# A change to a kernel

A Trainium2 kernel in raw Bass. Each change is traced through the code before it is run; then its result is given, and at the end why.

## The inputs

From the reference program:

~~~python
kernel_name = 'mk_adaln_d1_jaxref_r8_7c14a1'
~~~

The reference program's inputs, by name, type and shape:

~~~text
L0_attn_x: float32 [8, 512, 128]
L0_attn_A: float32 [64, 64]
L0_attn_Bw: float32 [64, 128]
L0_attn_Bb: float32 [64]
L0_attn_Cw: float32 [128, 64]
L0_attn_Cb: float32 [128]
L0_attn_Dw: float32 [128, 128]
L0_attn_Db: float32 [128]
L0_attn_W_ih: float32 [384, 128]
L0_attn_b_ih: float32 [384]
L0_attn_W_hh: float32 [384, 128]
L0_attn_b_hh: float32 [384]
L0_attn_proj_w: float32 [128, 128]
L0_attn_proj_b: float32 [128]
L0_attn_gate_w: float32 [2, 128]
L0_attn_gate_b: float32 [2]
L0_ffn_gate_w: float32 [8, 128]
L0_ffn_w1: float32 [8, 128, 512]
L0_ffn_b1: float32 [8, 512]
L0_ffn_w2: float32 [8, 512, 128]
L0_ffn_b2: float32 [8, 128]
L0_c: float32 [8, 128]
L0_wmod: float32 [128, 768]
~~~

## The kernel

This version passes the check below. Parts that the changes do not touch are left out, as marked.

~~~python
import concourse.bass as bass
from concourse import mybir
from contextlib import ExitStack
F32 = mybir.dt.float32
BF16 = mybir.dt.bfloat16
I32 = mybir.dt.int32
U32 = mybir.dt.uint32
ALU = mybir.AluOpType
ACT = mybir.ActivationFunctionType
AX = mybir.AxisListType
P = 128
B = 8
T = 16
NT = 32
SSM = 64
E = 8
FC = 4
EPS = 1e-5
BANK = 512
R_WIDE, N_WIDE, Z_WIDE, S_WIDE = 16, 32, 48, 128
HW = 64
KB = 3
W_HH, W_IH, W_B, W_DG = 0, 3 * P, 6 * P, 7 * P
W_PROJ = W_DG + P + 2
W_ROUTE = W_PROJ + P
W_MOD = W_ROUTE + E
W_ALL = W_MOD + 6 * P
BI_ALL = 2 * P + 2
CB_N, CB_IH, CB_HH = 0, 2, 5
CB_ALL = 8
C_ID, C_SCORE = 0, P
C_ALL = C_SCORE + E
Y_S, Y_G, Y_R = 0, P, P + 2
SEED_STEPS = 6
BIAS_STEPS = 9
SIZE = [6, 6, 6, 6, 5, 3]
NG = len(SIZE)
FIRST = [sum(SIZE[:k]) for k in range(NG)]
GMAX = max(SIZE)
SMAX = GMAX + E - 1
SLOT0 = [sum(SIZE[:k]) + k * (E - 1) for k in range(NG + 1)]
NSLOT = SLOT0[NG]
DISPATCH_STEPS = 10
PLACE_STEPS = 5
BLOCKS = -(-(E * GMAX + E - 1) // FC) * FC
NBUF = 4
RING = 12
W_EXP = 2 * FC * P + FC + P
BUSY_EARLY = (3, 4, 5, 6, 7, 9, 10, 14, 15)
BUSY_LATE = (1, 2, 3, 4, 5, 6, 7, 8, 9, 10, 14, 15)
LATE = 26
def group_of_tile(j):
    return max(k for k in range(NG) if FIRST[k] <= j)
def group_of_slot(n):
    return max(k for k in range(NG) if SLOT0[k] <= n)
def last_tile(k):
    return FIRST[k] + SIZE[k] - 1
def place_at(j, n):
    if n < 2:
        return (j + 2) * T - 1
    return (j + 2) * T + (n - 2 if j + 2 < NT else 0)
def dispatch_at(k, n):
    at = (last_tile(k) + 2) * T
    return at + (2 + n if at < NT * T else 1 + n // 3)
def scatter_at(j):
    return (j + 2) * T + (4 if j + 2 < NT else 0)
def rows_at(k):
    return dispatch_at(k, DISPATCH_STEPS - 1) + 1
# ... lines 69 to 81 left out
        for what in todo:
# ... lines 83 to 95 left out
PAIR_AT, X_AT, Y_AT = schedule()
Y_STEP = {n: u for u, n in Y_AT.items()}
# ... lines 98 to 111 left out
GATHER_AT, FINAL_AT = final_steps()
U_END = max(FINAL_AT.values()) + 4
def adaln_kernel(nc, x, silu_in, weights, ssm_weights, w1, b1, w2, b2, col_bias, bias_a, bias_b,
                 bias_const, const, out):
    ctx = ExitStack()
    with ctx:
        def sb(name, shape, dt=F32):
            return ctx.enter_context(nc.sbuf_tensor(name, shape, dt))
        def bank(name):
            return ctx.enter_context(nc.psum_tensor(name, [P, 512], F32))
        def sem(name):
            return ctx.enter_context(nc.semaphore(name))
        x_sb = sb("x_sb", [P, NT * P])
        w_sb = sb("w_sb", [P, W_ALL])
        ws_sb = sb("ws_sb", [P, 2 * P])
        w_all = sb("w_all", [P, E, W_EXP])
        wx = sb("wx", [P, NBUF, W_EXP])
        wx1, wx2 = wx[:, :, 0:FC * P], wx[:, :, FC * P:2 * FC * P]
        bx1, bx2 = wx[:, :, 2 * FC * P:2 * FC * P + FC], wx[:, :, 2 * FC * P + FC:W_EXP]
        cb_sb = sb("cb_sb", [P, CB_ALL])
        gate_bias = sb("gate_bias", [P, 3])
        r_seed = sb("r_seed", [P, P])
        n_seed = sb("n_seed", [P, 2 * P])
        zs_seed = sb("zs_seed", [P, 2 * P])
        const_sb = sb("const_sb", [P, C_ALL])
        ba_sb = sb("ba_sb", [KB, BI_ALL])
        bb_sb = sb("bb_sb", [KB, BI_ALL])
        bc_sb = sb("bc_sb", [KB, KB])
        part_f = sb("part_f", [KB, BI_ALL])
        part_b = sb("part_b", [KB, BI_ALL], BF16)
# ... lines 142 to 150 left out
        zeros = sb("zeros", [P, BANK])
# ... lines 152 to 166 left out
        h1T = sb("h1T", [P, 2, P])
# ... lines 168 to 188 left out
        before = sb("before", [P, P], BF16)
# ... lines 190 to 210 left out
        xs_sb = sb("xs_sb", [P, NBUF, P])
        xT = sb("xT", [P, 2, P])
        hid_a = sb("hid_a", [P, 2, P])
        hid_b = sb("hid_b", [P, 2, P])
        y_sb = sb("y_sb", [P, NBUF, P])
        yg = sb("yg", [P, 4, P])
        fin_g = sb("fin_g", [P, P])
        o_sb = sb("o_sb", [P, 2, P])
        nr_bank = [bank("nr_bank0"), bank("nr_bank1")]
        zs_bank = bank("zs_bank")
        hid_bank = [bank("hid_bank_a"), bank("hid_bank_b")]
        y_bank, x_bank = bank("y_bank"), bank("x_bank")
        work = bank("work")
        rows = [nc.dram_tensor(f"rows{g}", (BLOCKS * P, P), F32) for g in range(3)]
        c_loaded, s_loaded, m_loaded = sem("c_loaded"), sem("s_loaded"), sem("m_loaded")
        x0_loaded, w_loaded, x_loaded = sem("x0_loaded"), sem("w_loaded"), sem("x_loaded")
        bias_loaded = sem("bias_loaded")
        bias_step, ones_set, ws_cleared = sem("bias_step"), sem("ones_set"), sem("ws_cleared")
        ct_sig_done, ct_done, ct_ready = sem("ct_sig_done"), sem("ct_done"), sem("ct_ready")
        mod_filled, mod_copied, mod_step, mod_ready = (
            sem("mod_filled"), sem("mod_copied"), sem("mod_step"), sem("mod_ready"))
        s_ready, bank_filled, w_all_loaded = sem("s_ready"), sem("bank_filled"), sem("w_all_loaded")
        state_zeroed, zeros_set, ring_cleared = sem("state_zeroed"), sem("zeros_set"), sem("ring_cleared")
        h_hist_ready, s_hist_ready = sem("h_hist_ready"), sem("s_hist_ready")
        r_ready, z_ready, rn_ready, s_fac_ready = sem("r_ready"), sem("z_ready"), sem("rn_ready"), sem("s_fac_ready")
        sig_ready = sem("sig_ready")
        r_seeded, n_seeded, zs_seeded, seed_step = sem("r_seeded"), sem("n_seeded"), sem("zs_seeded"), sem("seed_step")
        pre_n_ready, hs_ready, tanh_ready, h_ready = (
            sem("pre_n_ready"), sem("hs_ready"), sem("tanh_ready"), sem("h_ready"))
        ve1_done, ve2_done, rs1_ready, rs2_ready = sem("ve1_done"), sem("ve2_done"), sem("rs1_ready"), sem("rs2_ready")
        ln1_step, h1_ready = sem("ln1_step"), sem("h1_ready")
        h1T_filled, h1T_ready = sem("h1T_filled"), sem("h1T_ready")
        y_filled, gates_ready, yr_ready, mix_ready = (
# ... lines 244 to 252 left out
        scattered, xs_loaded = [sem(f"scattered{g}") for g in range(3)], [sem(f"xs_loaded{b}") for b in range(NBUF)]
        wx_loaded = [sem(f"wx_loaded{b}") for b in range(NBUF)]
        y_stored = [sem(f"y_stored{b}") for b in range(NBUF)]
        yg_loaded = [sem(f"yg_loaded{b}") for b in range(4)]
        x_filled, xT_ready = sem("x_filled"), sem("xT_ready")
        w1a_ready, w1b_ready, relu_a_ready, relu_b_ready = (
            sem("w1a_ready"), sem("w1b_ready"), sem("relu_a_ready"), sem("relu_b_ready"))
        w2_done, y_ready, fin_step, o_ready, stored = (
            sem("w2_done"), sem("y_ready"), sem("fin_step"), sem("o_ready"),
            [sem("stored0"), sem("stored1")])
        def ge(eng, s, n):
            if n > 0:
                eng.wait_ge(s, n)
        def exists(tile):
            return 0 <= tile < NT
        def steps(step):
            for u in range(U_END):
                step(u, u // T, u // T % 2, u % T)
        def below(n, b, m):
            return len(range(b, n, m)) if n > b else 0
        def r_cols(q, t, width=B):
            return nr_bank[1 - q][:, 2 * P + t * B:2 * P + t * B + width]
        def n_pairs(q, t, width=B):
            return nr_bank[q][:, 2 * t * B:2 * (t * B + width)].rearrange("p (b k) -> p b k", k=2)
        def h_of(q, t, width=B):
            return h_ring[:, q, t, 0:3 * width].rearrange("p (b m) -> p b m", m=3)[:, :, 2]
        def z_cols(g, width=B):
            at = 2 * P + g % (2 * T) * B
            return zs_bank[:, at:min(at + width, 4 * P)]
        def s_cols(g, rows=P, width=B):
            at = g % (2 * T) * B
            return zs_bank[0:rows, at:at + width]
        def zs_tile(c):
            at = c % 2 * P
            return zs_bank[:, :].rearrange("p (g n) -> p g n", g=2)[:, :, at:at + P]
        mod_sa, mod_ca, mod_ga, mod_sb, mod_cb, mod_gb = (mod[:, k * P:(k + 1) * P] for k in range(6))
        ident = const_sb[:, C_ID:C_ID + P]
        ones_tok = ones_bf[0:KB, :]
        block = ctx.enter_context(nc.Block())
        @block.sync
        def _(eng):
# ... lines 294 to 296 left out
            eng.dma_start(const_sb[:, :], const[:, :]).then_inc(s_loaded, 16)
            eng.dma_start(w_sb[:, 0:W_MOD], weights[:, 0:W_MOD]).then_inc(w_loaded, 16)
            eng.wait_ge(ws_cleared, 1)
            eng.dma_start(ws_sb[0:SSM, 0:SSM], ssm_weights[:, 0:SSM]).then_inc(w_loaded, 16)
# ... lines 301 to 305 left out
            for part, at, n in ((w1, 0, FC * P), (w2, FC * P, FC * P), (b1, 2 * FC * P, FC), (b2, 2 * FC * P + FC, P)):
                eng.dma_start(w_all[:, :, at:at + n],
                              part[:, :].rearrange("p (e n) -> p e n", e=E)).then_inc(w_all_loaded, 16)
            eng.wait_ge(zeros_set, 1)
            def zero_rows(g):
                eng.dma_start(rows[g].ap().rearrange("(p s r) d -> p s (r d)", p=P, r=FC),
                              zeros[:, :].unsqueeze(1).to_broadcast([P, BLOCKS // FC, BANK])
                              ).then_inc(rows_zeroed[g], 16)
            def blocks(k):
                return rows[k % 3].ap().rearrange("(s p) d -> p s d", p=P)
            zero_rows(0)
            def load_expert(n):
# ... lines 318 to 323 left out
                e = eng.value_load(expert[0:1, k, s:s + 1], min_val=0, max_val=E - 1)
                eng.dma_start(wx[:, b:b + 1, :], w_all[:, bass.ds(e, 1), :]).then_inc(wx_loaded[b], 16)
                if s == 0:
                    eng.wait_ge(scattered[k % 3], 16 * sum(SIZE[i] for i in range(k % 3, k + 1, 3)))
                at = eng.value_load(place[0:1, k, s:s + 1], min_val=0, max_val=BLOCKS - 1)
                eng.dma_start(xs_sb[:, b:b + 1, :], blocks(k)[:, bass.ds(at, 1), :]).then_inc(xs_loaded[b], 16)
            def store_y(n):
                k, b = group_of_slot(n), n % NBUF
                s = n - SLOT0[k]
                ge(eng, y_ready, n + 1)
                at = eng.value_load(place[0:1, k, s:s + 1], min_val=0, max_val=BLOCKS - 1)
                eng.dma_start(blocks(k)[:, bass.ds(at, 1), :], y_sb[:, b:b + 1, :]).then_inc(y_stored[b], 16)
            load_at = {}
            for n in range(NSLOT):
# ... lines 338 to 342 left out
            def step(u, c, q, t):
                if t == 0 and c in (2, 6):
                    ge(eng, h_ready, u)
                    zero_rows(1 if c == 2 else 2)
                for n in load_at.get(u, []):
                    load_expert(n)
                if u - 1 in Y_AT:
                    store_y(Y_AT[u - 1])
                for j in range(NT):
                    if u == FINAL_AT[j] + 3:
                        ge(eng, o_ready, j + 1)
                        eng.dma_start(out[:, j * P:(j + 1) * P], o_sb[:, j % 2, :]).then_inc(stored[j % 2], 16)
# ... lines 355 to 358 left out
        def _(eng):
            eng.memset(zeros[:, :], 0.0).then_inc(zeros_set, 1)
            eng.memset(ws_sb[:, :], 0.0).then_inc(ws_cleared, 1)
            eng.memset(half[:, :], -0.5).then_inc(zeros_set, 1)
            eng.memset(eps[:, :], EPS).then_inc(zeros_set, 1)
            eng.memset(nhn[:, :, :, :], 0.0).then_inc(state_zeroed, 1)
            eng.memset(r_fac[:, :, :, 0], 0.0).then_inc(state_zeroed, 1)
            eng.memset(z_fac[:, :, :, 0], 0.0).then_inc(state_zeroed, 1)
            eng.memset(z_fac[:, :, :, 1], -1.0).then_inc(state_zeroed, 1)
            eng.memset(s_ring[:, 1, T - 1, :], 0.0).then_inc(state_zeroed, 1)
            eng.memset(s_ring[:, 0, :, :], 0.0).then_inc(state_zeroed, 1)
            nc.gpsimd.iota(order_i[:, :], [[1, P]], base=0, channel_multiplier=-1).then_inc(iota_set, 1)
            nc.gpsimd.iota(count_i[:, :], [[1, 16]], base=0, channel_multiplier=0).then_inc(iota_set, 1)
            nc.gpsimd.iota(block_i[:, :], [[P, E * GMAX]], base=0, channel_multiplier=0).then_inc(iota_set, 1)
            eng.wait_ge(zeros_set, 3)
            def rstd(j, mv, ve, rs, step, ve_done, ready):
                ge(eng, step, 3 * j + 2)
                ge(eng, ready, j)
                nc.gpsimd.tensor_tensor(ve[:, :], mv[:, 1:2], eps[:, :], ALU.add).then_inc(ve_done, 1)
                ge(eng, ve_done, j + 1)
                nc.gpsimd.tensor_tensor(rs[:, :], ve[:, :], half[:, :], ALU.pow).then_inc(ready, 1)
            def index(tensor, j):
                return bass.IndirectOffsetOnAxis(ap=tensor[:, j:j + 1], axis=0)
            def scatter(j):
                k = group_of_tile(j)
                if j == FIRST[k]:
                    eng.wait_ge(rows_zeroed[k % 3], 16)
                    if k >= 3:
                        for b in range(4):
                            ge(eng, yg_loaded[b], 16 * below(FIRST[k - 2], b, 4))
                eng.wait_ge(placed, PLACE_STEPS * (j + 1))
                nc.gpsimd.indirect_dma_start(rows[k % 3].ap(), index(pos, j),
                                             h2_ring[:, j % RING, :], None).then_inc(scattered[k % 3], 16)
            def gather(j):
                k = group_of_tile(j)
                for b in range(NBUF):
                    ge(eng, y_stored[b], 16 * below(SLOT0[k + 1], b, NBUF))
                ge(eng, o_ready, j - 3)
                nc.gpsimd.indirect_dma_start(yg[:, j % 4, :], None,
                                             rows[k % 3].ap(), index(pos, j)).then_inc(yg_loaded[j % 4], 16)
            rstd(0, mv1, ve1, rs1, ln1_step, ve1_done, rs1_ready)
            def step(u, c, q, t):
                if t == 0 and exists(c + 1):
                    rstd(c + 1, mv1, ve1, rs1, ln1_step, ve1_done, rs1_ready)
                if t == 6 and exists(c - 1):
                    rstd(c - 1, mv2, ve2, rs2, ln2_step, ve2_done, rs2_ready)
                for j in range(NT):
                    if u == scatter_at(j):
                        ge(eng, h_ready, min(u, NT * T))
                        scatter(j)
                    if u == GATHER_AT[j]:
                        ge(eng, h_ready, min(u, NT * T))
                        gather(j)
            steps(step)
        @block.scalar
        def _(eng):
            eng.dma_start(w_sb[:, W_MOD:], weights[:, W_MOD:]).then_inc(m_loaded, 16)
            eng.wait_ge(zeros_set, 1)
            def clear(ring, first, end, width):
                nc.scalar.copy(ring[:, 1, first:end, :], zeros[:, 0:width].unsqueeze(1).to_broadcast(
                    [P, end - first, width])).then_inc(ring_cleared, 1)
            clear(h_ring, 0, 8, 3 * HW)
            eng.wait_ge(c_loaded, 16)
# ... lines 422 to 424 left out
            for k in range(2):
# ... lines 426 to 428 left out
                nc.scalar.copy(mod[:, k * 3 * P:(k + 1) * 3 * P],
                               nr_bank[k][:, 0:3 * P]).then_inc(mod_copied, 1)
            def pre_transposed(j, q):
                ge(eng, h1T_filled, j + 1)
                nc.scalar.copy(h1T[:, q, :], work[:, 0:P]).then_inc(h1T_ready, 1)
            def seed_r(q):
                nc.scalar.copy(r_cols(q, 0, P), r_seed[:, :]).then_inc(r_seeded, 1)
            def seed_zs(q):
                nc.scalar.copy(zs_tile(q), zs_seed[:, :].rearrange("p (g n) -> p g n", g=2)).then_inc(zs_seeded, 1)
            def exponentials(j):
                ge(eng, ld_ready, j + 1)
                ge(eng, onehot_ready, j)
                nc.scalar.activation(sp[:, :], ld[:, :], ACT.Sigmoid).then_inc(sp_ready, 1)
                nc.scalar.activation(sn[:, :], ld[:, :], ACT.Sigmoid, scale=-1.0).then_inc(sp_ready, 1)
            def step(g, c, q, t):
                if 0 < g <= NT * T:
                    ge(eng, s_ready, g)
                    nc.scalar.activation(s_fac[0:SSM, 0, :], s_cols(g - 1, SSM), ACT.Copy)
                    nc.scalar.activation(s_fac[0:SSM, 1, :], s_cols(g - 1, SSM), ACT.Sigmoid).then_inc(s_fac_ready, 1)
                if exists(c):
                    ge(eng, r_ready, g + 1)
                    nc.scalar.activation(r_fac[:, t % 2, :, 1], r_cols(q, t),
                                         ACT.Sigmoid).then_inc(rn_ready, 1)
                    if t == 12 and exists(c - 1):
                        exponentials(c - 1)
                    ge(eng, z_ready, g + 1)
                    nc.scalar.activation(z_fac[:, t % 2, :, 2], z_cols(g), ACT.Sigmoid).then_inc(sig_ready, 1)
                    ge(eng, pre_n_ready, g + 1)
                    nc.scalar.activation(nhn[:, t % 2, :, 0:3:2],
                                         n_pairs(q, t)[:, :, 1:2].to_broadcast([P, B, 2]),
                                         ACT.Tanh).then_inc(tanh_ready, 1)
                    if t == 3 and exists(c + 1):
                        seed_r(1 - q)
                    if t == 5 and exists(c + 1):
                        ge(eng, hs_ready, g)
                        seed_zs(1 - q)
                elif t == 12 and exists(c - 1):
                    exponentials(c - 1)
                if exists(c - 1) and t == 0:
                    ge(eng, h_ready, c * T)
                    nc.scalar.copy(h_hist[:, :].rearrange("p (t b) -> p t b", b=B),
                                   h_ring[:, 1 - q, :, 0:3 * B].rearrange("p t (b m) -> p t b m", m=3)[:, :, :, 2]
                                   ).then_inc(h_hist_ready, 1)
                if exists(c - 1) and t == 1:
                    ge(eng, hs_ready, c * T)
                    nc.scalar.copy(s_hist[:, :].rearrange("p (t b) -> p t b", b=B),
                                   s_ring[:, 1 - q, :, 0:B]).then_inc(s_hist_ready, 1)
                if g in X_AT:
                    n = X_AT[g]
                    ge(eng, x_filled, n + 1)
                    nc.scalar.copy(xT[:, n % 2, :], x_bank[:, 0:P]).then_inc(xT_ready, 1)
                if PAIR_AT.get(g, " ")[0] in "AC":
                    kind, n = PAIR_AT[g]
                    h = kind == "C"
                    ge(eng, w1a_ready, 2 * n + h + 1)
                    nc.scalar.activation(hid_a[:, h, :], hid_bank[0][:, 0:P], ACT.Relu,
                                         bias=bx1[:, n % NBUF, 2 * h:2 * h + 1]).then_inc(relu_a_ready, 1)
                if exists(c + 1):
                    if t == 7:
                        pre_transposed(c + 1, 1 - q)
                j = c - 1
                if exists(j):
                    if t == 3:
                        ge(eng, y_filled, j + 1)
                        nc.scalar.activation(g_sb[:, :], work[:, Y_G:Y_G + 2], ACT.Sigmoid).then_inc(gates_ready, 1)
                        ge(eng, gates_ready, j + 1)
                        nc.scalar.activation(yr_sb[:, :], work[:, Y_R:Y_R + P], ACT.Copy,
                                             scale=g_sb[:, 1:2]).then_inc(yr_ready, 1)
                    if t == 9:
                        ge(eng, h2T_filled, j + 1)
                        nc.scalar.copy(h2T[:, 1 - q, :], work[:, 0:P]).then_inc(h2T_ready, 1)
            eng.wait_ge(seed_step, SEED_STEPS)
            eng.wait_ge(mod_copied, 2)
            seed_r(0)
            eng.wait_ge(bank_filled, 1)
            seed_zs(0)
            pre_transposed(0, 0)
            steps(step)
        @block.vector
        def _(eng):
            nc.vector.memset(h_ring[:, 1, T - 1, :], 0.0).then_inc(state_zeroed, 1)
            nc.vector.memset(h_ring[:, 0, :, :], 0.0).then_inc(state_zeroed, 1)
# ... lines 511 to 513 left out
            nc.vector.tensor_copy(ct_tok[:, :].rearrange("p (t b) -> p t b", b=B),
                                  ct_sig[:, :].unsqueeze(1).to_broadcast([P, T, B])).then_inc(ct_ready, 1)
            def layer_norm(j, st, mv, rs, xc, scale, shift, out, step, rs_ready, ready, part):
                xs = x_sb[:, j * P:(j + 1) * P]
                if part == 0:
# ... lines 519 to 526 left out
                if part == 3:
                    ge(eng, step, 3 * j + 3)
                    ge(eng, rs_ready, j + 1)
                    nc.vector.scalar_tensor_tensor(out=out, in0=xc[:, :], scalar=rs[:, 0:1], in1=shift,
                                                   op0=ALU.mult, op1=ALU.add).then_inc(ready, 1)
            def pre(j, part):
                if part == 3:
                    ge(eng, h1T_filled, j)
                layer_norm(j, st1, mv1, rs1, xc1, mod_ca, mod_sa, h1[:, :], ln1_step, rs1_ready, h1_ready, part)
            def post(j, part):
                if part == 3 and j >= RING:
                    k = group_of_tile(j - RING)
                    ge(eng, scattered[k % 3], 16 * sum(SIZE[i] for i in range(k % 3, k + 1, 3)))
                layer_norm(j, st2, mv2, rs2, xc2, mod_cb, mod_sb, h2_ring[:, j % RING, :], ln2_step, rs2_ready, h2_ready,
                           part)
# ... lines 542 to 545 left out
            eng.wait_ge(zeros_set, 1)
            nc.vector.tensor_tensor(gate_bias[:, :], cb_sb[:, CB_IH:CB_IH + 3], cb_sb[:, CB_HH:CB_HH + 3],
                                    ALU.add).then_inc(seed_step, 1)
            eng.wait_ge(seed_step, 1)
            nc.vector.tensor_scalar(r_seed[:, :], zeros[:, 0:P], gate_bias[:, 0:1], None, ALU.add).then_inc(seed_step, 1)
            seed_n = n_seed[:, :].rearrange("p (c k) -> p c k", k=2)
            for g in range(2):
                nc.vector.tensor_scalar(zs_seed[:, g * P:(g + 1) * P], zeros[:, 0:P], gate_bias[:, 2 - g:3 - g], None,
                                        ALU.add).then_inc(seed_step, 1)
                nc.vector.tensor_scalar(seed_n[:, :, g], zeros[:, 0:P], cb_sb[:, CB_N + g:CB_N + g + 1], None,
                                        ALU.add).then_inc(seed_step, 1)
            eng.wait_ge(seed_step, SEED_STEPS)
            eng.wait_ge(mod_copied, 1)
            nc.vector.tensor_scalar(mod_ca, mod_ca, 1.0, None, ALU.add).then_inc(mod_step, 1)
            eng.wait_ge(mod_step, 1)
            for part in range(2, 4):
                pre(0, part)
            def seed_n_part(q, part):
                half = slice(part * P, (part + 1) * P)
                nc.vector.tensor_copy(nr_bank[q][:, half], n_seed[:, half]).then_inc(n_seeded, 1)
            seed_n_part(0, 0)
            seed_n_part(0, 1)
# ... lines 568 to 570 left out
            ms = mod_s[:, :].rearrange("p (s n) -> p s n", n=P)
            nc.vector.tensor_scalar(mod_cb, mod_cb, 1.0, None, ALU.add).then_inc(mod_step, 1)
            nc.vector.tensor_scalar(ms, gates, 0.0, 2.0, ALU.is_ge, ALU.mult).then_inc(mod_step, 1)
            nc.vector.scalar_tensor_tensor(out=ma, in0=gates, scalar=-1.0, in1=gates,
                                           op0=ALU.mult, op1=ALU.max).then_inc(mod_step, 1)
            eng.wait_ge(mod_step, 4)
            nc.vector.tensor_scalar(ma, ma, 0.25, None, ALU.max).then_inc(mod_step, 1)
            eng.wait_ge(mod_step, 5)
            nc.vector.scalar_tensor_tensor(out=gates, in0=ms, scalar=-1.0, in1=ma,
# ... lines 580 to 583 left out
            def bias_part(n):
# ... lines 585 to 593 left out
                if what == 1 and k == 0:
                    nc.vector.tensor_scalar(bias_bf[:, :], part_b[:, :], mask, None, ALU.mult).then_inc(bias_step, 1)
                if what == 1 and k > 0:
                    nc.vector.scalar_tensor_tensor(out=bias_bf[:, :], in0=part_b[:, :], scalar=mask,
# ... lines 598 to 625 left out
            def route_sum(j):
                ge(eng, route_step, 5 * j + 4)
                nc.vector.reduce_sum(esum[:, :], ex[:, :], AX.X).then_inc(route_step, 1)
            def tables(n):
                if n == 0:
                    eng.wait_ge(iota_set, 3)
                    nc.vector.tensor_scalar(before[:, :], order_i[:, :], 0.0, None, ALU.is_gt).then_inc(tables_set, 1)
                if n == 1:
                    nc.vector.tensor_copy(count[:, :], count_i[:, :]).then_inc(tables_set, 1)
                    nc.vector.tensor_copy(block_row[:, :, :].rearrange("p e i -> p (e i)"),
                                          block_i[:, :]).then_inc(tables_set, 1)
                if n == 2:
                    eng.wait_ge(tables_set, 4)
# ... lines 639 to 656 left out
            def lay_out(k, n):
# ... lines 658 to 686 left out
                if n == 9:
                    nc.vector.tensor_scalar(expert[:, k, 0:s], expert_f[:, 0:s], float(E - 1), None,
                                            ALU.min).then_inc(dispatch, 1)
            def step(g, c, q, t):
                if g == 0:
# ... lines 692 to 702 left out
                if 0 < g <= NT * T:
                    ge(eng, s_fac_ready, g)
                    nc.vector.tensor_tensor(s_ring[0:SSM, pq, pt, 0:B], s_fac[0:SSM, 0, :], s_fac[0:SSM, 1, :],
                                            ALU.mult).then_inc(hs_ready, 1)
                if exists(c):
                    if t in (1, 2) and exists(c + 1):
# ... lines 709 to 713 left out
                if g in Y_AT:
# ... lines 715 to 717 left out
                    nc.vector.tensor_tensor(y_sb[:, n % NBUF, :], y_bank[:, 0:P], bx2[:, n % NBUF, :],
                                            ALU.add).then_inc(y_ready, 1)
                if exists(c):
                    ge(eng, tanh_ready, g + 1)
# ... lines 722 to 731 left out
                if PAIR_AT.get(g, " ")[0] in "AC":
# ... lines 733 to 735 left out
                    nc.vector.tensor_scalar(hid_b[:, h, :], hid_bank[1][:, 0:P],
                                            bx1[:, n % NBUF, 2 * h + 1:2 * h + 2], 0.0,
                                            ALU.add, ALU.max).then_inc(relu_b_ready, 1)
                for i in range(NT):
                    for n in range(PLACE_STEPS):
# ... lines 741 to 780 left out
                                                ALU.add).then_inc(o_ready, 1)
            steps(step)
        @block.tensor
        def _(eng):
            mm = nc.tensor.matmul
            eng.wait_ge(zeros_set, 1)
            for filled in (nr_bank[0], nr_bank[1], zs_bank):
                last = mm(filled[:, :], zeros[:, 0:P], zeros[:, :], start=True, stop=True)
            last.then_inc(bank_filled, 1)
            eng.wait_ge(ct_ready, 1)
            eng.wait_ge(m_loaded, 16)
            for k in range(2):
                mm(nr_bank[k][:, 0:3 * P], ct_tok[:, :], w_sb[:, W_MOD + k * 3 * P:W_MOD + (k + 1) * 3 * P],
                   start=False, stop=True, skip_group_check=True).then_inc(mod_filled, 1)
            for _ in range(2):
                mm(x_bank[:, :], zeros[:, 0:P], zeros[:, :], start=True, stop=True)
            def pre(j, q, part):
                if part == 0:
                    ge(eng, h1_ready, j + 1)
                    nc.tensor.transpose(work[:, 0:P], h1[:, :], ident).then_inc(h1T_filled, 1)
                if part == 1:
                    ge(eng, n_seeded, 2 * j + 2)
                    ge(eng, h1T_ready, j + 1)
                    mm(n_pairs(q, 0, P)[:, :, 1], w_sb[:, W_IH + 2 * P:W_IH + 3 * P], h1T[:, q, :],
                       start=False, stop=True, skip_group_check=True)
                if part == 2:
                    ge(eng, r_seeded, j + 1)
                    mm(r_cols(q, 0, P), w_sb[:, W_IH:W_IH + P], h1T[:, q, :],
                       start=False, stop=True, skip_group_check=True)
                if part in (3, 4):
                    g = part - 3
                    w = (W_B, W_IH + P)[g]
                    ge(eng, zs_seeded, j + 1)
                    mm(zs_tile(q)[:, g, :], w_sb[:, w:w + P], h1T[:, q, :], start=False, stop=True,
                       skip_group_check=True)
            eng.wait_ge(s_loaded, 32)
            pre(0, 0, 0)
            eng.wait_ge(w_loaded, 48)
            for part in range(1, 5):
                pre(0, 0, part)
            eng.wait_ge(state_zeroed, 8)
            def state_space(g, pq, pt):
                return mm(s_cols(g, width=S_WIDE), ws_sb[:, 0:P], s_ring[:, pq, pt, :],
                          start=False, stop=True, skip_group_check=True)
            def hold_clock(u, width):
                ge(eng, xT_ready, sum(at < u for at in X_AT))
                mm(x_bank[:, 0:width], ident, w_sb[:, W_MOD:W_MOD + width], start=True, stop=True)
            def experts(u):
                if u in X_AT:
                    n = X_AT[u]
                    eng.wait_ge(xs_loaded[n % NBUF], 16 * (n // NBUF + 1))
                    ge(eng, xT_ready, n)
                    nc.tensor.transpose(x_bank[:, 0:P], xs_sb[:, n % NBUF, :],
                                        ident).then_inc(x_filled, 1)
                if u in PAIR_AT:
                    kind, n = PAIR_AT[u]
                    b = n % NBUF
                    if kind in "AC":
                        h = kind == "C"
                        if not h:
                            eng.wait_ge(wx_loaded[b], 16 * (n // NBUF + 1))
                            ge(eng, xT_ready, n + 1)
                        at = 2 * h * P
                        ge(eng, relu_a_ready, 2 * n + h)
                        mm(hid_bank[0][:, 0:P], wx1[:, b, at:at + P], xT[:, n % 2, :],
                           start=True, stop=True).then_inc(w1a_ready, 1)
                        ge(eng, relu_b_ready, 2 * n + h)
                        mm(hid_bank[1][:, 0:P], wx1[:, b, at + P:at + 2 * P], xT[:, n % 2, :],
                           start=True, stop=True).then_inc(w1b_ready, 1)
                    else:
                        h = kind == "B"
                        at = 2 * h * P
                        if not h:
                            ge(eng, y_ready, n)
                        ge(eng, relu_a_ready, 2 * n + h + 1)
                        mm(y_bank[:, 0:P], hid_a[:, h, :], wx2[:, b, at:at + P], start=not h, stop=False)
                        ge(eng, relu_b_ready, 2 * n + h + 1)
                        mm(y_bank[:, 0:P], hid_b[:, h, :], wx2[:, b, at + P:at + 2 * P],
                           start=False, stop=h).then_inc(w2_done, 1)
            def step(g, c, q, t):
                if g == T:
                    eng.wait_ge(bias_step, BIAS_STEPS)
                    eng.wait_ge(ones_set, 1)
                    eng.wait_ge(ring_cleared, 4)
                pq, pt = (q, t - 1) if t else (1 - q, T - 1)
                if exists(c):
                    ge(eng, h_ready, g)
                    h = h_of(pq, pt, HW)
                    mm(r_cols(q, t, R_WIDE), w_sb[:, W_HH:W_HH + P], h[:, 0:R_WIDE],
                       start=False, stop=True, skip_group_check=True).then_inc(r_ready, 1)
                    if t == 4 and exists(c + 1):
                        ge(eng, r_seeded, c + 2)
                    mm(n_pairs(q, t, N_WIDE)[:, :, 0], w_sb[:, W_HH + 2 * P:W_HH + 3 * P], h[:, 0:N_WIDE],
                       start=False, stop=True, skip_group_check=True).then_inc(rn_ready, 1)
                    ge(eng, s_fac_ready, g)
                    z = z_cols(g, Z_WIDE)
                    mm(z, w_sb[:, W_HH + P:W_HH + 2 * P], h[:, 0:z.shape[1]],
                       start=False, stop=True, skip_group_check=True).then_inc(z_ready, 1)
                    if g not in PAIR_AT:
                        hold_clock(g, P if c > 0 and t in (0, 1, 2, 9, 10, 11, 12, 13) else 2 * P)
                j = c - 1
                if exists(j):
                    jq = 1 - q
                    if t == 0:
                        ge(eng, ld_ready, j)
                        ge(eng, placed, PLACE_STEPS * (j - 1) + 2)
# ... lines 887 to 893 left out
                    if t == 2:
                        ge(eng, s_hist_ready, c)
                        mm(work[:, Y_S:Y_S + P], s_hist[:, :], ws_sb[:, P:2 * P],
                           start=False, stop=True).then_inc(y_filled, 1)
                    if t == 9:
                        ge(eng, h2_ready, j + 1)
                        if exists(c + 1):
                            ge(eng, h1T_ready, c + 2)
                        nc.tensor.transpose(work[:, 0:P], h2_ring[:, j % RING, :], ident).then_inc(h2T_filled, 1)
                    if t == 10:
                        ge(eng, h2T_ready, j + 1)
                        mm(work[:, 0:E], h2T[:, jq, :], w_sb[:, W_ROUTE:W_ROUTE + E],
                           start=True, stop=True).then_inc(logits_filled, 1)
                if exists(c + 1):
                    if t == 7:
                        ge(eng, mix_ready, c)
                        pre(c + 1, 1 - q, 0)
                experts(g)
                if exists(c - 1) and t == 14:
                    j = c - 1
                    ge(eng, onehot_ready, c)
                    if c == 1:
                        eng.wait_ge(tables_set, 4)
                    mm(work[:, 0:E], before[:, :], onehot[:, j, :], start=True, stop=True, skip_group_check=True)
                    mm(work[:, E:2 * E], ones_bf[:, :], onehot[:, j, :],
                       start=False, stop=True, skip_group_check=True).then_inc(rank_filled, 1)
                if exists(c + 1) and t == 8:
                    ge(eng, rn_ready, 2 * g + 2)
                    pre(c + 1, 1 - q, 1)
                if exists(c):
                    if t == 5 and exists(c + 1):
                        ge(eng, zs_seeded, c + 2)
                    ge(eng, hs_ready, g)
                    ge(eng, sig_ready, g + 1)
                    if exists(c + 1) and t in (12, 13):
                        pre(c + 1, 1 - q, t - 9)
                    state_space(g, pq, pt).then_inc(s_ready, 1)
                if exists(c + 1) and t == 11:
                    ge(eng, tanh_ready, g + 1)
                    pre(c + 1, 1 - q, 2)
            steps(step)
def kernel(**inputs):
    import numpy as np
    import concourse.bacc as bacc
    from concourse.bass_utils import run_bass_kernel_spmd
    a = {k.removeprefix("L0_"): np.asarray(v) for k, v in inputs.items()}
    f32 = np.float32
    def zeros(*shape):
        return np.zeros(shape, f32)
    x = a["attn_x"].reshape(B, NT, T, P).transpose(2, 0, 1, 3).reshape(P, NT * P)
    bw = zeros(P, P)
    bw[:, 0:SSM] = a["attn_Bw"].T
    weights = np.concatenate([a["attn_W_hh"].T, a["attn_W_ih"].T, bw, a["attn_Dw"].T, a["attn_gate_w"].T,
                              a["attn_proj_w"].T, a["ffn_gate_w"].T, a["wmod"]], axis=1)
    ssm_weights = np.concatenate([a["attn_A"].T, a["attn_Cw"].T], axis=1)
    w1 = a["ffn_w1"].transpose(1, 0, 2).reshape(P, E * FC * P)
    w2 = a["ffn_w2"].reshape(E, FC, P, P).transpose(2, 0, 1, 3).reshape(P, E * FC * P)
    b1 = a["ffn_b1"].reshape(E * FC, P).T
    bb = zeros(P)
    bb[0:SSM] = a["attn_Bb"]
    b_ih, b_hh = a["attn_b_ih"].reshape(3, P), a["attn_b_hh"].reshape(3, P)
    col_bias = np.stack([b_hh[2], b_ih[2], b_ih[0], b_ih[1], bb, b_hh[0], b_hh[1], zeros(P)], axis=1)
    def rows(*parts):
        return np.tile(np.concatenate(parts), (KB, 1))
    bias_a = rows(a["attn_Cb"], a["attn_gate_b"], a["attn_proj_b"])
    bias_b = rows(a["attn_Db"], zeros(2), zeros(P))
    part_mask = np.eye(KB, dtype=f32)
    const = zeros(P, C_ALL)
    const[:, C_ID:C_ID + P] = np.eye(P, dtype=f32)
    const[:, C_SCORE:C_SCORE + E] = np.arange(E, 0, -1, dtype=f32)
    arrays = dict(x=x, silu_in=a["c"].T, weights=weights, ssm_weights=ssm_weights, w1=w1, b1=b1, w2=w2, b2=np.tile(a["ffn_b2"].reshape(-1), (P, 1)),
                  col_bias=col_bias, bias_a=bias_a, bias_b=bias_b, bias_const=part_mask, const=const)
    nc = bacc.Bacc("TRN2", target_bir_lowering=False, num_devices=1)
    feeds, args = {}, []
    for name, array in arrays.items():
        array = np.ascontiguousarray(array)
        feeds[f"in_{name}"] = array
        args.append(nc.dram_tensor(f"in_{name}", array.shape, mybir.dt.from_np(array.dtype),
                                   kind="ExternalInput").ap())
    args.append(nc.dram_tensor("out_0", (P, NT * P), F32, kind="ExternalOutput").ap())
    adaln_kernel(nc, *args)
    r = run_bass_kernel_spmd(nc, [feeds], core_ids=[0])
    o = np.asarray(r.results[0]["out_0"]).reshape(T, B, NT, P)
    return np.ascontiguousarray(o.transpose(1, 2, 0, 3).reshape(B, NT * T, P))
~~~

## The check

Each version is built for the chip and then run in the instruction-level simulator with its race detector on. The run must end, and the outputs must be finite and agree with the reference within bounds. A version can fail by a data race, a semaphore race, a deadlock, NaN or inf, wrong values, a read of memory that it has not written, or a refusal by the build. The simulator fills memory that was never written with NaN and refuses most reads of bytes that still belong to an earlier tile. The race detector takes semaphore waits and drains, with what follows from them, as order. Queue order serves between TensorE's matmuls and transposes, except in the row-tile case below; on another engine it does not order a compute instruction's write after an earlier compute instruction's read, whatever the distance. It also counts as data races, when nothing orders them, two engines on one PSUM bank and 32-partition quadrant, reads included; two matmuls from different row tiles of one tiling mode into one bank and quadrant; and two Pool instructions in which different Q7 cores both read or both write the same 16 partitions, the cores being counted from each operand's start partition. A wait on an engine's compute instruction covers its earlier compute instructions. Most reads of SBUF or PSUM bytes last written under another tensor's name are refused, padding included.

## Change 1, to the kernel above

~~~diff
--- before.py
+++ after.py
@@ -17,7 +17,7 @@
 FC = 4
 EPS = 1e-5
 BANK = 512
-R_WIDE, N_WIDE, Z_WIDE, S_WIDE = 16, 32, 48, 128
+R_WIDE, N_WIDE, Z_WIDE, S_WIDE = 16, 32, 32, 128
 HW = 64
 KB = 3
 W_HH, W_IH, W_B, W_DG = 0, 3 * P, 6 * P, 7 * P
@@ -132,7 +132,7 @@
         gate_bias = sb("gate_bias", [P, 3])
         r_seed = sb("r_seed", [P, P])
         n_seed = sb("n_seed", [P, 2 * P])
-        zs_seed = sb("zs_seed", [P, 2 * P])
+        z_seed, s_seed = sb("z_seed", [P, P]), sb("s_seed", [P, P])
         const_sb = sb("const_sb", [P, C_ALL])
         ba_sb = sb("ba_sb", [KB, BI_ALL])
         bb_sb = sb("bb_sb", [KB, BI_ALL])
@@ -217,9 +217,9 @@
         fin_g = sb("fin_g", [P, P])
         o_sb = sb("o_sb", [P, 2, P])
         nr_bank = [bank("nr_bank0"), bank("nr_bank1")]
-        zs_bank = bank("zs_bank")
+        z_bank, s_bank = bank("z_bank"), bank("s_bank")
         hid_bank = [bank("hid_bank_a"), bank("hid_bank_b")]
-        y_bank, x_bank = bank("y_bank"), bank("x_bank")
+        y_bank = bank("y_bank")
         work = bank("work")
         rows = [nc.dram_tensor(f"rows{g}", (BLOCKS * P, P), F32) for g in range(3)]
         c_loaded, s_loaded, m_loaded = sem("c_loaded"), sem("s_loaded"), sem("m_loaded")
@@ -234,7 +234,8 @@
         h_hist_ready, s_hist_ready = sem("h_hist_ready"), sem("s_hist_ready")
         r_ready, z_ready, rn_ready, s_fac_ready = sem("r_ready"), sem("z_ready"), sem("rn_ready"), sem("s_fac_ready")
         sig_ready = sem("sig_ready")
-        r_seeded, n_seeded, zs_seeded, seed_step = sem("r_seeded"), sem("n_seeded"), sem("zs_seeded"), sem("seed_step")
+        r_seeded, n_seeded, z_seeded, s_seeded, seed_step = (
+            sem("r_seeded"), sem("n_seeded"), sem("z_seeded"), sem("s_seeded"), sem("seed_step"))
         pre_n_ready, hs_ready, tanh_ready, h_ready = (
             sem("pre_n_ready"), sem("hs_ready"), sem("tanh_ready"), sem("h_ready"))
         ve1_done, ve2_done, rs1_ready, rs2_ready = sem("ve1_done"), sem("ve2_done"), sem("rs1_ready"), sem("rs2_ready")
@@ -277,14 +278,11 @@
         def h_of(q, t, width=B):
             return h_ring[:, q, t, 0:3 * width].rearrange("p (b m) -> p b m", m=3)[:, :, 2]
         def z_cols(g, width=B):
-            at = 2 * P + g % (2 * T) * B
-            return zs_bank[:, at:min(at + width, 4 * P)]
+            at = g % (2 * T) * B
+            return z_bank[:, at:at + width]
         def s_cols(g, rows=P, width=B):
             at = g % (2 * T) * B
-            return zs_bank[0:rows, at:at + width]
-        def zs_tile(c):
-            at = c % 2 * P
-            return zs_bank[:, :].rearrange("p (g n) -> p g n", g=2)[:, :, at:at + P]
+            return s_bank[0:rows, at:at + width]
         mod_sa, mod_ca, mod_ga, mod_sb, mod_cb, mod_gb = (mod[:, k * P:(k + 1) * P] for k in range(6))
         ident = const_sb[:, C_ID:C_ID + P]
         ones_tok = ones_bf[0:KB, :]
@@ -433,8 +431,10 @@
                 nc.scalar.copy(h1T[:, q, :], work[:, 0:P]).then_inc(h1T_ready, 1)
             def seed_r(q):
                 nc.scalar.copy(r_cols(q, 0, P), r_seed[:, :]).then_inc(r_seeded, 1)
-            def seed_zs(q):
-                nc.scalar.copy(zs_tile(q), zs_seed[:, :].rearrange("p (g n) -> p g n", g=2)).then_inc(zs_seeded, 1)
+            def seed_z(q):
+                nc.scalar.copy(z_bank[:, q * P:(q + 1) * P], z_seed[:, :]).then_inc(z_seeded, 1)
+            def seed_s(q):
+                nc.scalar.copy(s_bank[:, q * P:(q + 1) * P], s_seed[:, :]).then_inc(s_seeded, 1)
             def exponentials(j):
                 ge(eng, ld_ready, j + 1)
                 ge(eng, onehot_ready, j)
@@ -449,6 +449,8 @@
                     ge(eng, r_ready, g + 1)
                     nc.scalar.activation(r_fac[:, t % 2, :, 1], r_cols(q, t),
                                          ACT.Sigmoid).then_inc(rn_ready, 1)
+                    if t == 5 and exists(c + 1):
+                        seed_s(1 - q)
                     if t == 12 and exists(c - 1):
                         exponentials(c - 1)
                     ge(eng, z_ready, g + 1)
@@ -460,8 +462,7 @@
                     if t == 3 and exists(c + 1):
                         seed_r(1 - q)
                     if t == 5 and exists(c + 1):
-                        ge(eng, hs_ready, g)
-                        seed_zs(1 - q)
+                        seed_z(1 - q)
                 elif t == 12 and exists(c - 1):
                     exponentials(c - 1)
                 if exists(c - 1) and t == 0:
@@ -476,7 +477,7 @@
                 if g in X_AT:
                     n = X_AT[g]
                     ge(eng, x_filled, n + 1)
-                    nc.scalar.copy(xT[:, n % 2, :], x_bank[:, 0:P]).then_inc(xT_ready, 1)
+                    nc.scalar.copy(xT[:, n % 2, :], hid_bank[0][:, P:2 * P]).then_inc(xT_ready, 1)
                 if PAIR_AT.get(g, " ")[0] in "AC":
                     kind, n = PAIR_AT[g]
                     h = kind == "C"
@@ -501,7 +502,8 @@
             eng.wait_ge(mod_copied, 2)
             seed_r(0)
             eng.wait_ge(bank_filled, 1)
-            seed_zs(0)
+            seed_z(0)
+            seed_s(0)
             pre_transposed(0, 0)
             steps(step)
         @block.vector
@@ -550,7 +552,7 @@
             nc.vector.tensor_scalar(r_seed[:, :], zeros[:, 0:P], gate_bias[:, 0:1], None, ALU.add).then_inc(seed_step, 1)
             seed_n = n_seed[:, :].rearrange("p (c k) -> p c k", k=2)
             for g in range(2):
-                nc.vector.tensor_scalar(zs_seed[:, g * P:(g + 1) * P], zeros[:, 0:P], gate_bias[:, 2 - g:3 - g], None,
+                nc.vector.tensor_scalar((z_seed, s_seed)[g][:, :], zeros[:, 0:P], gate_bias[:, 1 + g:2 + g], None,
                                         ALU.add).then_inc(seed_step, 1)
                 nc.vector.tensor_scalar(seed_n[:, :, g], zeros[:, 0:P], cb_sb[:, CB_N + g:CB_N + g + 1], None,
                                         ALU.add).then_inc(seed_step, 1)
@@ -784,7 +786,7 @@
         def _(eng):
             mm = nc.tensor.matmul
             eng.wait_ge(zeros_set, 1)
-            for filled in (nr_bank[0], nr_bank[1], zs_bank):
+            for filled in (nr_bank[0], nr_bank[1], z_bank, s_bank):
                 last = mm(filled[:, :], zeros[:, 0:P], zeros[:, :], start=True, stop=True)
             last.then_inc(bank_filled, 1)
             eng.wait_ge(ct_ready, 1)
@@ -793,7 +795,7 @@
                 mm(nr_bank[k][:, 0:3 * P], ct_tok[:, :], w_sb[:, W_MOD + k * 3 * P:W_MOD + (k + 1) * 3 * P],
                    start=False, stop=True, skip_group_check=True).then_inc(mod_filled, 1)
             for _ in range(2):
-                mm(x_bank[:, :], zeros[:, 0:P], zeros[:, :], start=True, stop=True)
+                mm(hid_bank[1][:, :], zeros[:, 0:P], zeros[:, :], start=True, stop=True)
             def pre(j, q, part):
                 if part == 0:
                     ge(eng, h1_ready, j + 1)
@@ -807,12 +809,14 @@
                     ge(eng, r_seeded, j + 1)
                     mm(r_cols(q, 0, P), w_sb[:, W_IH:W_IH + P], h1T[:, q, :],
                        start=False, stop=True, skip_group_check=True)
-                if part in (3, 4):
-                    g = part - 3
-                    w = (W_B, W_IH + P)[g]
-                    ge(eng, zs_seeded, j + 1)
-                    mm(zs_tile(q)[:, g, :], w_sb[:, w:w + P], h1T[:, q, :], start=False, stop=True,
-                       skip_group_check=True)
+                if part == 3:
+                    ge(eng, z_seeded, j + 1)
+                    mm(z_bank[:, q * P:(q + 1) * P], w_sb[:, W_IH + P:W_IH + 2 * P], h1T[:, q, :],
+                       start=False, stop=True, skip_group_check=True)
+                if part == 4:
+                    ge(eng, s_seeded, j + 1)
+                    mm(s_bank[:, q * P:(q + 1) * P], w_sb[:, W_B:W_B + P], h1T[:, q, :],
+                       start=False, stop=True, skip_group_check=True)
             eng.wait_ge(s_loaded, 32)
             pre(0, 0, 0)
             eng.wait_ge(w_loaded, 48)
@@ -823,40 +827,31 @@
                 return mm(s_cols(g, width=S_WIDE), ws_sb[:, 0:P], s_ring[:, pq, pt, :],
                           start=False, stop=True, skip_group_check=True)
             def hold_clock(u, width):
-                ge(eng, xT_ready, sum(at < u for at in X_AT))
-                mm(x_bank[:, 0:width], ident, w_sb[:, W_MOD:W_MOD + width], start=True, stop=True)
-            def experts(u):
-                if u in X_AT:
-                    n = X_AT[u]
-                    eng.wait_ge(xs_loaded[n % NBUF], 16 * (n // NBUF + 1))
-                    ge(eng, xT_ready, n)
-                    nc.tensor.transpose(x_bank[:, 0:P], xs_sb[:, n % NBUF, :],
-                                        ident).then_inc(x_filled, 1)
-                if u in PAIR_AT:
-                    kind, n = PAIR_AT[u]
-                    b = n % NBUF
-                    if kind in "AC":
-                        h = kind == "C"
-                        if not h:
-                            eng.wait_ge(wx_loaded[b], 16 * (n // NBUF + 1))
-                            ge(eng, xT_ready, n + 1)
-                        at = 2 * h * P
-                        ge(eng, relu_a_ready, 2 * n + h)
-                        mm(hid_bank[0][:, 0:P], wx1[:, b, at:at + P], xT[:, n % 2, :],
-                           start=True, stop=True).then_inc(w1a_ready, 1)
-                        ge(eng, relu_b_ready, 2 * n + h)
-                        mm(hid_bank[1][:, 0:P], wx1[:, b, at + P:at + 2 * P], xT[:, n % 2, :],
-                           start=True, stop=True).then_inc(w1b_ready, 1)
-                    else:
-                        h = kind == "B"
-                        at = 2 * h * P
-                        if not h:
-                            ge(eng, y_ready, n)
-                        ge(eng, relu_a_ready, 2 * n + h + 1)
-                        mm(y_bank[:, 0:P], hid_a[:, h, :], wx2[:, b, at:at + P], start=not h, stop=False)
-                        ge(eng, relu_b_ready, 2 * n + h + 1)
-                        mm(y_bank[:, 0:P], hid_b[:, h, :], wx2[:, b, at + P:at + 2 * P],
-                           start=False, stop=h).then_inc(w2_done, 1)
+                ge(eng, relu_b_ready, sum(at < u and what[0] in "AC" for at, what in PAIR_AT.items()))
+                mm(hid_bank[1][:, 0:width], ident, w_sb[:, W_MOD:W_MOD + width], start=True, stop=True)
+            def slot_rows(n):
+                eng.wait_ge(xs_loaded[n % NBUF], 16 * (n // NBUF + 1))
+                ge(eng, relu_a_ready, 2 * n)
+                nc.tensor.transpose(hid_bank[0][:, P:2 * P], xs_sb[:, n % NBUF, :], ident).then_inc(x_filled, 1)
+            def expert_half(u, second):
+                kind, n = PAIR_AT[u]
+                b, h = n % NBUF, kind in "CB"
+                at = (2 * h + second) * P
+                if kind in "AC":
+                    if kind == "A" and not second:
+                        eng.wait_ge(wx_loaded[b], 16 * (n // NBUF + 1))
+                        ge(eng, xT_ready, n + 1)
+                    ge(eng, (relu_a_ready, relu_b_ready)[second], 2 * n + h)
+                    mm(hid_bank[second][:, 0:P], wx1[:, b, at:at + P], xT[:, n % 2, :],
+                       start=True, stop=True).then_inc((w1a_ready, w1b_ready)[second], 1)
+                    return
+                if kind == "D" and not second:
+                    ge(eng, y_ready, n)
+                ge(eng, (relu_a_ready, relu_b_ready)[second], 2 * n + h + 1)
+                last = mm(y_bank[:, 0:P], (hid_a, hid_b)[second][:, h, :], wx2[:, b, at:at + P],
+                          start=kind == "D" and not second, stop=kind == "B" and second)
+                if second:
+                    last.then_inc(w2_done, 1)
             def step(g, c, q, t):
                 if g == T:
                     eng.wait_ge(bias_step, BIAS_STEPS)
@@ -872,12 +867,11 @@
                         ge(eng, r_seeded, c + 2)
                     mm(n_pairs(q, t, N_WIDE)[:, :, 0], w_sb[:, W_HH + 2 * P:W_HH + 3 * P], h[:, 0:N_WIDE],
                        start=False, stop=True, skip_group_check=True).then_inc(rn_ready, 1)
-                    ge(eng, s_fac_ready, g)
+                    if t == 6 and exists(c + 1):
+                        ge(eng, z_seeded, c + 2)
                     z = z_cols(g, Z_WIDE)
                     mm(z, w_sb[:, W_HH + P:W_HH + 2 * P], h[:, 0:z.shape[1]],
                        start=False, stop=True, skip_group_check=True).then_inc(z_ready, 1)
-                    if g not in PAIR_AT:
-                        hold_clock(g, P if c > 0 and t in (0, 1, 2, 9, 10, 11, 12, 13) else 2 * P)
                 j = c - 1
                 if exists(j):
                     jq = 1 - q
@@ -908,7 +902,20 @@
                     if t == 7:
                         ge(eng, mix_ready, c)
                         pre(c + 1, 1 - q, 0)
-                experts(g)
+                if g in X_AT:
+                    slot_rows(X_AT[g])
+                if g in PAIR_AT:
+                    expert_half(g, False)
+                elif exists(c):
+                    hold_clock(g, P if c > 0 and t in (0, 1, 2, 9, 10, 11, 12, 13) else 2 * P)
+                if exists(c):
+                    if t == 5 and exists(c + 1):
+                        ge(eng, s_seeded, c + 2)
+                    ge(eng, hs_ready, g)
+                    ge(eng, s_fac_ready, g)
+                    state_space(g, pq, pt).then_inc(s_ready, 1)
+                if g in PAIR_AT:
+                    expert_half(g, True)
                 if exists(c - 1) and t == 14:
                     j = c - 1
                     ge(eng, onehot_ready, c)
@@ -917,20 +924,15 @@
                     mm(work[:, 0:E], before[:, :], onehot[:, j, :], start=True, stop=True, skip_group_check=True)
                     mm(work[:, E:2 * E], ones_bf[:, :], onehot[:, j, :],
                        start=False, stop=True, skip_group_check=True).then_inc(rank_filled, 1)
-                if exists(c + 1) and t == 8:
-                    ge(eng, rn_ready, 2 * g + 2)
-                    pre(c + 1, 1 - q, 1)
-                if exists(c):
-                    if t == 5 and exists(c + 1):
-                        ge(eng, zs_seeded, c + 2)
-                    ge(eng, hs_ready, g)
-                    ge(eng, sig_ready, g + 1)
-                    if exists(c + 1) and t in (12, 13):
-                        pre(c + 1, 1 - q, t - 9)
-                    state_space(g, pq, pt).then_inc(s_ready, 1)
-                if exists(c + 1) and t == 11:
-                    ge(eng, tanh_ready, g + 1)
-                    pre(c + 1, 1 - q, 2)
+                if exists(c + 1):
+                    if t == 8:
+                        ge(eng, rn_ready, 2 * g + 2)
+                    if t == 11:
+                        ge(eng, tanh_ready, g + 1)
+                    if t == 12:
+                        ge(eng, sig_ready, g + 1)
+                    if t in (8, 11, 12, 13):
+                        pre(c + 1, 1 - q, max(t - 9, 1))
             steps(step)
 def kernel(**inputs):
     import numpy as np
~~~

### Trace

1. The diff, in order.
   - `Z_WIDE` goes from 48 to 32.
   - `zs_seed` is split into `z_seed` and `s_seed`, each [128,128].
   - `zs_bank` is split into `z_bank` and `s_bank`, and `x_bank` goes.
   - `zs_seeded` is split into `z_seeded` and `s_seeded`.
   - `z_cols` and `s_cols` index their own banks, and `zs_tile` goes.
   - ScalarE: `seed_s(1 - q)` runs at t == 5 after the r sigmoid. `seed_z(1 - q)` runs at the old place without `ge(eng, hs_ready, g)`. The xT copy reads `hid_bank[0][:, P:2 * P]`. The prologue seeds both banks.
   - VectorE: two seed tiles are written, with bias columns 1 and 2.
   - TensorE prologue: four banks are filled, the two warming matmuls go to `hid_bank[1]`, and parts 3 and 4 of `pre` become z and s.
   - TensorE helpers: `hold_clock` uses `hid_bank[1]`, and `experts` becomes `slot_rows` and `expert_half`.
   - TensorE step: `s_fac_ready` moves from before z to before `state_space`. A z seed wait appears at t == 6. `state_space` moves earlier, between the two expert halves. Parts 1 to 4 of `pre` stand at the end of the step, and the `sig_ready` wait remains only at t == 12.

2. Do the banks fit? The list is nr 2, z 1, s 1, hid 2, y 1, work 1, which makes 8 banks of 2 KiB. PSUM has 8. SBUF keeps the same total, since 256 fp32 columns become 128 + 128.

3. Are indices in range? `z_cols` for g % 32 = 31 starts at 248 and ends at 280. `s_cols` with width 128 ends at 376. Both are below 512. Columns 256 and up were filled with zeros by `mm(filled[:, :], ..., start=True)`, which also sets the bits. The wide parts add products of the zero columns of `h_ring` and `s_ring`, so they change no value. At g = 15, z covers 120 to 152 and adds zero to the other tile's first columns.

4. Do the seeds have the right values and order? `z_seed` takes `gate_bias[:, 1:2]`, and `s_seed` takes `gate_bias[:, 2:3]`. The old code gave columns P and up (z) index 1, and columns below P (s) index 2. These are the same pairs. `SEED_STEPS` stays 6: one, one, and two per trip for two trips. ScalarE waits for `seed_step` 6 and `bank_filled` 1, the latter on the last of four fills, before `seed_z(0)` and `seed_s(0)`.

5. Is z at step g safe without `s_fac_ready`? ScalarE reads `z_cols(g - 1)` before its tanh of that step. VectorE waits for `tanh_ready` before it makes h, and TensorE waits for `h_ready` g. The read is therefore over. At t = 5, `seed_z` follows `ge(eng, z_ready, g + 1)`, and the next z matmul at t = 6 waits for `z_seeded` c + 2. With c = 0 that is 2: one prologue seed and one from step 5. This closes.

6. Is `seed_s` at t = 5 safe? ScalarE has passed `ge(eng, s_ready, g)`, so `state_space` g - 1 is done, and `state_space` g waits for `s_seeded` c + 2. Its write over columns that ScalarE read at t = 0 is ordered too: that read raises `s_fac_ready`, TensorE waits for it before `state_space`, which raises `s_ready`, and ScalarE waits for that in the next step. This closes.

7. Does each `state_space` stay apart from the reads of s? It waits for `s_fac_ready` g, whose increment sits on the second read of `s_cols(g - 1)` and covers the first. It also waits for `hs_ready` g, for the ring entry it consumes. This closes for `state_space` itself.

8. Part 3 of `pre` at t = 12 writes `z_bank`. ScalarE's read of `z_cols(g)` could overlap, but `ge(eng, sig_ready, g + 1)` stands just before it. ScalarE's following read waits for `z_ready` g + 2, on a matmul issued after part 3, and matmuls complete in program order. This closes on both sides.

9. Part 4 at t = 13 writes `s_bank[:, (1-q)*P ...]`. Is it ordered against the reads of `s_bank`? Take g = 13, c = 0, q = 0. TensorE issues `state_space(g, pq, pt).then_inc(s_ready, 1)`, which brings `s_ready` to 14. Only then, at the end of the same step, comes `pre(c + 1, 1 - q, max(t - 9, 1))`, with max(4, 1) = 4. Its only wait is `ge(eng, s_seeded, j + 1)` with j = 1, which is met since step 5. It writes columns 128 to 255 over all four quadrants.

10. ScalarE at g = 14 waits for `ge(eng, s_ready, g)`, that is 14, and reads `s_cols(13, SSM)`: columns 104 to 111, partitions 0 to 63, of the same bank. The value 14 is already there when `state_space` completes, before part 4 does. Could another wait order them? In step 13 ScalarE waits for `r_ready`, `z_ready` and `pre_n_ready`, none of which is raised after part 4. `x_filled` and `w1a_ready`, where present, are raised before `state_space`. In the other direction, TensorE waits for `s_fac_ready` 14 only before `state_space` of step 14, after part 4. Nothing orders the pair. In the old code parts 3 and 4 stood before `state_space`, so `s_ready` covered them.

11. Disjoint columns do not help. The Trainium skill's PSUM page says that a TensorE write and a ScalarE read in one bank and quadrant collide even at different addresses. Quadrants 0 and 1 are shared here.

12. The moved x transpose: `slot_rows(n)` waits for `relu_a_ready` 2n, and the A matmul waits for `xT_ready` n + 1. If the schedule put an X at or before the previous slot's C, the first wait would block. The deciding lines of `schedule` are left out. In any case X comes after group 0's dispatch, far beyond step 13.

13. `hold_clock` writes `hid_bank[1]` after waiting for every earlier A or C relu in `relu_b_ready`, and it runs only when g is not in `PAIR_AT`. `expert_half` keeps the waits and start flags of the old pairs. These close.

14. Forecast: the bank splits, widths and seeds hold. The certain fault, met first at g = 13 and again in each later tile that has a successor, is the write of part 4 to `s_bank` after `s_ready` has been raised. It is unordered with ScalarE's read of the same bank and quadrants. The race detector should report a PSUM bank conflict.

Verdict before the run: it fails with a data race (chance of passing: 4 in 100).

### Result

The version failed with a data race.

~~~text
PsumBankConflict: PSUM bank conflict (core 0): Activation READ(s_bank) and the earlier PE WRITE(s_bank) both use PSUM bank 3, partitions 0-31, and nothing orders them: the earlier instruction is PE instruction #88 and engine Activation is only synchronized with PE instructions through #87.
Prior Instruction I-16996 :  PE Matmult wait:S[s_seeded]>=2 out=[dt.float32@s_bank_set+128:[[512, 128], [1, 128]]] in=[dt.float32@h1T_set+128:[[256, 128], [1, 128]], dt.float32@w_sb_set+768:[[1930, 128], [1, 128]]] start_tensor_calc=False stop_tensor_calc=True tile_size=(128, 128) tile_position=(0, 0) 
Current Instruction I-4568 : ACT Activation wait:S[s_ready]>=14 out=[dt.float32@s_fac_set:[[16, 64], [1, 8]]] in=[dt.float32@s_bank_set+104:[[512, 64], [1, 8]], 0, 1, 0] func=ActivationFunctionType.Copy 
~~~

## Trying a fix

Steps 9 and 10 found this fault. PE instruction #88 is part 4 writing `s_bank` from column 128 under `s_seeded` 2; the Activation's wait for `s_ready` 14 reaches only #87, so its read at column 104 is unordered in bank 3.

~~~diff
--- before.py
+++ after.py
@@ -914,4 +914,6 @@
                     ge(eng, hs_ready, g)
                     ge(eng, s_fac_ready, g)
+                    if t == 13 and exists(c + 1):
+                        pre(c + 1, 1 - q, 4)
                     state_space(g, pq, pt).then_inc(s_ready, 1)
                 if g in PAIR_AT:
@@ -932,5 +934,5 @@
                     if t == 12:
                         ge(eng, sig_ready, g + 1)
-                    if t in (8, 11, 12, 13):
+                    if t in (8, 11, 12):
                         pre(c + 1, 1 - q, max(t - 9, 1))
             steps(step)
~~~

Part 4 now follows the wait for `s_fac_ready` g, so the previous read of `s_bank` is over, and precedes `state_space`, whose `s_ready` then covers it for the next read. Both only add to seeded columns, so their order keeps the sums. No count or space changes. The remaining risk is step 12: if the left-out schedule puts an X at or before the previous slot's C, `slot_rows` blocks, and the first fault hid it. Chance of passing: 82 in 100.

The patched version passed the check.

The pass confirms that the conflict on `s_bank` is gone and that the order of waits closes in the simulator; the patched version was not run on a chip. It cures the fault and gives up only the late place of part 4, which again stands before the matmul that raises `s_ready`. The forecast's "only add to seeded columns" is too wide: at t == 13 of an odd tile `state_space` reaches columns 256 and up, which were filled with zeros.

## Why change 1 failed

The check counts two engines on one PSUM bank and quadrant as a race unless waits order them, and the Trainium skill's PSUM page has the rule for disjoint columns too. A wait on a matmul's semaphore covers earlier matmuls and no later one. Before the change, parts 3 and 4 stood ahead of `state_space`, behind the waits for `s_fac_ready` and `sig_ready`, so its increment covered both. A chip is exposed whenever the two accesses overlap.

The trace in hindsight. Steps 9 to 11 decided it, and their numbers agree with the message. Step 12 leans on left-out lines of `schedule` for "X comes after group 0's dispatch". The pass of the patched version settles for the simulator its doubt about a blocked wait. It also bears out, in the simulator, the bank splits, the narrower z write, the moved transpose and part 3 at t == 12, none of which the patch touched.

To carry over. When a matmul is moved relative to the one that raises a semaphore, check that each write to a PSUM bank and quadrant that another engine reads is, for each of that engine's reads, the previous one as well as the next, either issued before the increment on which that read relies or waits until that read is over, even where the columns are disjoint.
